# Layernormed depthwise convolution and quantised feed-forward block, both with residuals

A Trainium2 kernel in raw Bass, and a series of changes to it. Each change is traced through the code, then its result is given.

The kernel walks 448 chunks of eight image columns through a software pipeline in which each engine runs its own step function over the same step numbers: a prologue, a loop of 56 steps per trip, and a tail. DVE and ACT normalise a chunk into `images`, PE convolves each finished pair of images, channel by channel, with band matrices that were built during setup, and ACT saves the result back over the images. Pool adds it to `xf`, a ring of seven chunks, and DVE normalises that sum, rounds it to 8 bits and hands it to PE for transposes and two matrix products. ACT moves PSUM results out, DVE adds biases and rounds, Pool adds the second residual, and sp stores the chunk. All order between engines comes from counted semaphores.

## The reference

~~~python
import numpy as np
import jax
import jax.numpy as jnp
def _softmax(x, axis=-1):
    return jax.nn.softmax(x, axis=axis)
def _gelu(x):
    return jax.nn.gelu(x, approximate=True)
def _silu(x):
    return jax.nn.silu(x)
def _sigmoid(x):
    return jax.nn.sigmoid(x)
def _layernorm(x, axis=-1, eps=1e-5):
    m = jnp.mean(x, axis=axis, keepdims=True)
    v = jnp.var(x, axis=axis, keepdims=True)
    return (x - m) / jnp.sqrt(v + eps)
def _scatter_add(tgt, idx, src, axis=0):
    return tgt.at[idx].add(src)
def _segment_sum(src, seg, n):
    return jax.ops.segment_sum(src, seg, n)
kernel_name = 'mk_metaformer_d1_conv_nhwc96_1182cf'
def setup_inputs(seed: int = 0):
    np.random.seed(seed)
    _w = jnp.asarray
    def _rec_inputs():
        import jax
        import jax.numpy as jnp
        _gk = jax.random.key(seed)
        x = 0.0001108 + 1 * jax.random.normal(jax.random.fold_in(_gk, 1), (32, 112, 112, 96), jnp.float32)
        return x
    x = _rec_inputs()
    def _L0_conv_setup():
        import jax, jax.numpy as jnp
        import numpy as np
        CH = 96
        key = jax.random.key(seed)
        x = jax.random.normal(key, (32, 112, 112, CH), dtype=jnp.float32)
        base = jnp.array([[1.0, 0.0, -1.0], [0.0, 1.0, 0.0], [-1.0, 0.0, 1.0]], dtype=jnp.float32)
        kernel = jnp.tile(base[:, :, None, None], (1, 1, 1, CH))
        return {'x': x, 'kernel': kernel}
    _L0_conv_all = _L0_conv_setup()
    _L0_conv_in = {k: v for k, v in _L0_conv_all.items() if k in ('kernel', )}
    del _L0_conv_all
    def _L0_ffn_setup():
        import jax, jax.numpy as jnp
        import numpy as np
        def _float_quantize(x, exp_bits, man_bits):
            bias = 2 ** (exp_bits - 1) - 1
            _, e = jnp.frexp(x)
            e = e - 1
            e = jnp.maximum(e, 1 - bias)
            scale = jnp.exp2((e - man_bits).astype(x.dtype))
            q = jnp.round(x / scale) * scale
            max_val = jnp.asarray((2.0 - 2.0 ** (-man_bits)) * 2.0 ** bias, x.dtype)
            q = jnp.where(jnp.abs(q) > max_val, jnp.sign(q) * jnp.inf, q)
            return jnp.where(x == 0, jnp.zeros_like(x), q)
        EXP_MUL, MAN_MUL = (5, 2)
        EXP_ACC, MAN_ACC = (5, 10)
        q_mul = lambda x: _float_quantize(x, EXP_MUL, MAN_MUL)
        q_acc = lambda x: _float_quantize(x, EXP_ACC, MAN_ACC)
        def _qlinear(x, W, b):
            y = q_acc(jnp.einsum('bsk,nk->bsn', q_mul(x), q_mul(W)))
            return q_acc(y + q_mul(b))
        key = jax.random.key(seed)
        ks = jax.random.split(key, 5)
        n_embd, hidden = (96, 4 * 96)
        B, S = (16, 4096)
        s_in = 1.0 / np.sqrt(n_embd)
        s_h = 1.0 / np.sqrt(hidden)
        return {'x': jax.random.normal(ks[0], (B, S, n_embd), jnp.float32), 'W1': jax.random.normal(ks[1], (hidden, n_embd), jnp.float32) * s_in, 'b1': jax.random.normal(ks[2], (hidden,), jnp.float32) * s_in, 'W2': jax.random.normal(ks[3], (n_embd, hidden), jnp.float32) * s_h, 'b2': jax.random.normal(ks[4], (n_embd,), jnp.float32) * s_h}
    _L0_ffn_all = _L0_ffn_setup()
    _L0_ffn_in = {k: v for k, v in _L0_ffn_all.items() if k in ('W1', 'b1', 'W2', 'b2', )}
    del _L0_ffn_all
    return {
        "x": x,
        "L0_conv_kernel": _L0_conv_in["kernel"],
        "L0_ffn_W1": _L0_ffn_in["W1"],
        "L0_ffn_b1": _L0_ffn_in["b1"],
        "L0_ffn_W2": _L0_ffn_in["W2"],
        "L0_ffn_b2": _L0_ffn_in["b2"],
    }
def reference(x, L0_conv_kernel, L0_ffn_W1, L0_ffn_b1, L0_ffn_W2, L0_ffn_b2):
    import jax
    import jax.numpy as jnp
    def _L0_conv_ref(x, kernel):
        import jax, jax.numpy as jnp
        import numpy as np
        CH = 96
        y = jax.lax.conv_general_dilated(x, kernel, window_strides=(1, 1), padding='SAME', dimension_numbers=('NHWC', 'HWIO', 'NHWC'), feature_group_count=CH)
        return y + x
    def _L0_ffn_ref(x, W1, b1, W2, b2):
        import jax, jax.numpy as jnp
        import numpy as np
        def _float_quantize(x, exp_bits, man_bits):
            bias = 2 ** (exp_bits - 1) - 1
            _, e = jnp.frexp(x)
            e = e - 1
            e = jnp.maximum(e, 1 - bias)
            scale = jnp.exp2((e - man_bits).astype(x.dtype))
            q = jnp.round(x / scale) * scale
            max_val = jnp.asarray((2.0 - 2.0 ** (-man_bits)) * 2.0 ** bias, x.dtype)
            q = jnp.where(jnp.abs(q) > max_val, jnp.sign(q) * jnp.inf, q)
            return jnp.where(x == 0, jnp.zeros_like(x), q)
        EXP_MUL, MAN_MUL = (5, 2)
        EXP_ACC, MAN_ACC = (5, 10)
        q_mul = lambda x: _float_quantize(x, EXP_MUL, MAN_MUL)
        q_acc = lambda x: _float_quantize(x, EXP_ACC, MAN_ACC)
        def _qlinear(x, W, b):
            y = q_acc(jnp.einsum('bsk,nk->bsn', q_mul(x), q_mul(W)))
            return q_acc(y + q_mul(b))
        h = jax.nn.relu(_qlinear(x, W1, b1))
        y = _qlinear(h, W2, b2)
        return y
    def _gn(v, G=32, eps=1e-5):
        B_, H_, W_, C_ = v.shape
        g = v.reshape(B_, H_, W_, G, C_ // G)
        m = jnp.mean(g, axis=(1, 2, 4), keepdims=True)
        s = jnp.var(g, axis=(1, 2, 4), keepdims=True)
        return ((g - m) / jnp.sqrt(s + eps)).reshape(v.shape)
    def _ln_c(v, eps=1e-6):
        m = jnp.mean(v, axis=-1, keepdims=True)
        s = jnp.var(v, axis=-1, keepdims=True)
        return (v - m) / jnp.sqrt(s + eps)
    def _ln_t(v, eps=1e-5):
        m = jnp.mean(v, axis=-1, keepdims=True)
        s = jnp.var(v, axis=-1, keepdims=True)
        return (v - m) / jnp.sqrt(s + eps)
    def _to_tokens(v):
        B_, H_, W_, C_ = v.shape
        return v.reshape(B_, H_ * W_, C_)
    def _from_tokens(t, like):
        return t.reshape(like.shape)
    x = x + _L0_conv_ref(_ln_c(x), L0_conv_kernel)
    t = _to_tokens(x)
    t = t + _L0_ffn_ref(_ln_t(t), L0_ffn_W1, L0_ffn_b1, L0_ffn_W2, L0_ffn_b2)
    x = _from_tokens(t, x)
    return x
_drawn_inputs = setup_inputs
def setup_inputs(seed=0):
    import zlib
    import numpy as np
    out = dict(_drawn_inputs(seed))
    spreads = {}
    factors = {'L0_ffn_b2': 4.08}
    for name, (base, spread) in spreads.items():
        noise = np.random.default_rng([zlib.crc32(name.encode()), seed]).standard_normal(out[name].shape)
        drawn = base * np.exp(spread * noise) if base else spread * noise
        out[name] = jnp.asarray(drawn.astype(out[name].dtype))
    for name, factor in factors.items():
        out[name] = (out[name] * factor).astype(out[name].dtype)
    return out
~~~

## The kernel

This version passes the check below.

~~~python
from contextlib import ExitStack
import concourse.bass as bass
from concourse import mybir
F32 = mybir.dt.float32
F16 = mybir.dt.float16
BF16 = mybir.dt.bfloat16
F8 = mybir.dt.float8e5
I16 = mybir.dt.int16
U16 = mybir.dt.uint16
ALU = mybir.AluOpType
ACT = mybir.ActivationFunctionType
DY = 3
DX = 3
PAIR = 2
CG = 1
TAPS = PAIR * DX
IMGS = 2
CW = 8
HALF = CW // 2
BAND_RING = 3
NORM_RING = 2
FFN_RING = 7
ACT_COLS = 5
EPS_C = 1e-6
EPS_T = 1e-5
ROUND8 = 2.0 ** 31
def metaformer(nc, x, conv_kernel, w1, b1, w2, b2, bands, out):
    B, H, W, C = x.shape
    HID = w1.shape[0]
    P = 128
    J = HID // P
    CHUNKS = W // CW
    UNIT = IMGS * CHUNKS
    GROUPS = C // PAIR
    NB = C * DX
    TOK = CW * H
    assert W % CW == 0 and C % PAIR == 0 and HID % P == 0 and HALF * H <= 512 and PAIR * IMGS * W <= 512
    assert B % IMGS == 0 and 2 * GROUPS % BAND_RING == 0
    assert 2 * UNIT % NORM_RING == 0 and 2 * UNIT % FFN_RING == 0
    with ExitStack() as ctx:
        def sb(name, shape, dt):
            return ctx.enter_context(nc.sbuf_tensor(name, shape, dt))
        def ps(name, shape, dt=F32):
            return ctx.enter_context(nc.psum_tensor(name, shape, dt))
        def sem(name):
            return ctx.enter_context(nc.semaphore(name))
        images = sb("images", [H, 2, IMGS, C, W], F32)
        xf = sb("xf", [P, FFN_RING, CW, C], F32)
        xn = sb("xn", [H, NORM_RING, CW, C], F32)
        band_ring = sb("band_ring", [H, BAND_RING, TAPS, H], F32)
        hid = sb("hid", [P, 2, J * TOK + P - H], F16)
        xt = sb("xt", [P, 2, TOK // 2], U16)
        xq = sb("xq", [H, 2, HALF, P], BF16)
        y = sb("y", [H, 2, CW, C], F16)
        w1t = sb("w1t", [C, HID], F16)
        w2t = sb("w2t", [P, J, C], F16)
        b1q = sb("b1q", [P, J], F32)
        b2q = sb("b2q", [H, C], F16)
        ident = sb("ident", [P, P], BF16)
        stats = sb("stats", [H, 2, 2, CW, 3], F32)
        std = sb("std", [H, 2, 2, CW], F32)
        rstd = sb("rstd", [H, 2, CW], F32)
        neg_mean = sb("neg_mean", [H, 2, CW], F32)
        eps = sb("eps", [H, 2], F32)
        conv_ps = ps("conv_ps", [P, 2, 512])
        hid_ps = ps("hid_ps", [P, 2, 2, 512])
        xt_ps = ps("xt_ps", [P, 1024], BF16)
        y_ps = ps("y_ps", [P, 512])
        rstd_t = xt_ps[0:H, 512:512 + 2 * CW].bitcast(F32)
        xq_8 = xq[:, :, :, :].bitcast(F8).rearrange("p b v (c o) -> p b v c o", o=2)
        xt_8 = xt[:, :, :].bitcast(F8).rearrange("p b (v h o) -> p b v o h", v=HALF, o=2)
        STAGED_FROM = UNIT
        band_stage = images[:, 1, :, :, :].rearrange("p i c w -> p (i c w)")[:, 0:NB // 2 * H] \
            .rearrange("p (g n h) -> p g n h", g=GROUPS // 2, h=H)
        xf_flat = xf[:, :, :, :].rearrange("p r w c -> p (r w c)")
        free = [0]
        def staged(parts, n):
            a = xf_flat[0:parts, free[0]:free[0] + n]
            free[0] += n
            assert free[0] <= FFN_RING * CW * C
            return a
        ones = staged(H, 2 * H)
        PARTS = 3
        part_rows = [slice(32 * k, 32 * k + DY) for k in range(PARTS)]
        KP = 32 * (PARTS - 1) + DY
        shift = staged(KP, H).bitcast(BF16)
        is_centre = staged(KP, 1)
        taps_in = staged(KP, NB)
        taps = staged(KP, NB)
        part = staged(KP, NB).bitcast(BF16)[:, 0:NB]
        taps_16 = staged(KP, NB).bitcast(BF16)[:, 0:NB]
        w1f = staged(P, J * C).rearrange("p (j c) -> p j c", j=J)
        w2f = staged(C, HID)
        w_16 = staged(P, HID).bitcast(BF16)[:, 0:HID]
        w_8 = staged(P, HID).bitcast(F8)[:, 0:HID]
        b1_in = staged(P, J)
        b1_8 = staged(P, J).bitcast(F8)[:, 0:J]
        b2_in = staged(H, C)
        b2_8 = staged(H, C).bitcast(F8)[:, 0:C]
        SETUP_COLS = 2
        SETUPS = H // SETUP_COLS
        band_ps = [bank[0:H, 0:SETUP_COLS * NB // 2] for bank in (conv_ps[:, 0], conv_ps[:, 1], y_ps)]
        w1_in, w2_in, small_in, taps_sem = sem("w1_in"), sem("w2_in"), sem("small_in"), sem("taps_in")
        consts = sem("consts")
        prep = sem("prep")
        w_mm, w_copied = sem("w_mm"), sem("w_copied")
        band_mm = sem("band_mm")
        band_col = [sem("band_col_dve"), sem("band_col_act")]
        bands_out = [sem(f"bands_out{i}") for i in range(2)]
        xn_in = [sem(f"xn_in{i}") for i in range(NORM_RING)]
        xf_in = [sem(f"xf_in{i}") for i in range(FFN_RING)]
        x_out = [sem(f"x_out{i}") for i in range(FFN_RING)]
        band_in = [sem(f"band_in{i}") for i in range(BAND_RING)]
        conv_mm, conv_saved, with_conv = sem("conv_mm"), sem("conv_saved"), sem("with_conv")
        stats_done, std_done, rstd_done, neg_done = sem("stats_done"), sem("std_done"), sem("rstd_done"), sem("neg_done")
        normed = [sem("normed_act"), sem("normed_dve")]
        xq_done, xt_mm, xt_copied = sem("xq_done"), sem("xt_mm"), sem("xt_copied")
        hid_mm, hid_cast, hid_biased, hid_quant = sem("hid_mm"), sem("hid_cast"), sem("hid_biased"), sem("hid_quant")
        y_mm, y_cast, y_biased, summed = sem("y_mm"), sem("y_cast"), sem("y_biased"), sem("summed")
        LOOP = 2 * UNIT
        FFN_AT = UNIT
        CONV_AT = -2
        NORM_AT = -UNIT - 2
        LOOP_AT = FFN_AT + 4
        TOTAL = B * CHUNKS
        LAST = max(0, (TOTAL + NORM_AT - 2 - LOOP_AT) // LOOP)
        END = FFN_AT + TOTAL + 4
        def ffn_in(t):
            return 0 <= t - FFN_AT < TOTAL
        def norm_in(t):
            return 0 <= t - NORM_AT < TOTAL
        def conv_channels(t):
            m, k = divmod(t - CONV_AT, UNIT)
            return range(C * k // UNIT, C * (k + 1) // UNIT) if 0 <= m < B // IMGS else range(0)
        def saved_in(t, lo, hi):
            return [ch // PAIR for ch in conv_channels(t)[lo:hi] if ch % PAIR == PAIR - 1]
        def wait(eng, s, n):
            if not (isinstance(n, int) and n <= 0):
                eng.wait_ge(s, n)
        def chunk_at(e):
            k = e % CHUNKS
            return (e // UNIT) % 2, e // CHUNKS % IMGS, slice(CW * k, CW * k + CW)
        def dma_count(r, e, ring, per=LOOP):
            return (per // ring) * 16 * r + 16 * (e // ring + 1)
        def run(eng, step):
            for c in range(NORM_AT - 1, LOOP_AT):
                step(0, c, c)
            if LAST:
                with eng.Fori(0, LAST) as r:
                    for c in range(LOOP_AT, LOOP_AT + LOOP):
                        step(r, c, c)
            for c in range(LOOP_AT, END - LOOP * LAST):
                step(LAST, c, LOOP * LAST + c)
        with nc.Block() as block:
            @block.gpsimd
            def _(pool):
                for i, v in enumerate((EPS_T, EPS_C)):
                    op = pool.memset(eps[:, i:i + 1], v)
                op.then_inc(consts, 1)
                pool.memset(ones, 1.0).then_inc(consts, 1)
                pool.memset(ident[:, :], 1.0).then_inc(consts, 1)
                pool.memset(shift, 0.0).then_inc(consts, 1)
                pool.memset(taps_16, 0.0).then_inc(consts, 1)
                pool.wait_ge(consts, 5)
                for k, rows in enumerate(part_rows):
                    if k:
                        pool.wait_ge(consts, 5 + 2 * k)
                    pool.affine_select(out=shift[rows, :], in_=ones[rows, :], pattern=[[1, 2 * H]],
                                       compare_op=ALU.is_equal, fill=0.0, base=-(H - 2),
                                       channel_multiplier=-1).then_inc(consts, 1)
                    pool.affine_select(out=is_centre[rows, :], in_=ones[rows, 0:1], pattern=[[1, 1]],
                                       compare_op=ALU.is_equal, fill=0.0, base=1,
                                       channel_multiplier=-1).then_inc(consts, 1)
                pool.wait_ge(consts, 11)
                pool.affine_select(out=ident[:, :], in_=ident[:, :], pattern=[[1, P]], compare_op=ALU.is_equal,
                                   fill=0.0, base=0, channel_multiplier=-1).then_inc(consts, 1)
                pool.memset(xq[:, :, :, C:P], 0.0).then_inc(consts, 1)
                pool.memset(hid[:, :, J * TOK:], 0.0).then_inc(consts, 1)
                def add_conv(r, c):
                    e = c + 2 - FFN_AT
                    b, i, cols = chunk_at(e)
                    if e % UNIT == 0:
                        wait(pool, conv_saved, GROUPS * (2 * r + e // UNIT + 1))
                    pool.wait_ge(xf_in[e % FFN_RING], dma_count(r, e, FFN_RING))
                    x2 = xf[0:H, e % FFN_RING]
                    pool.tensor_tensor(x2, x2, images[:, b, i, :, cols].rearrange("p c w -> p w c"),
                                       ALU.add).then_inc(with_conv, 1)
                def add_ffn(r, c, t):
                    e = c - 3 - FFN_AT
                    if norm_in(t - 1):
                        wait(pool, normed[1], LOOP * r + c - NORM_AT)
                    wait(pool, y_biased, LOOP * r + e + 1)
                    res = xf[0:H, e % FFN_RING]
                    pool.tensor_tensor(res, res, y[:, e % 2], ALU.add).then_inc(summed, CW)
                def step(r, c, t):
                    if ffn_in(t - 3):
                        add_ffn(r, c, t)
                    if ffn_in(t + 2):
                        add_conv(r, c)
                run(pool, step)
            @block.sync
            def _(sp):
                for rows in part_rows:
                    sp.dma_start(taps_in[rows, :].rearrange("p (d c) -> p d c", d=DX),
                                 conv_kernel.rearrange("y x i c -> y x (i c)")).then_inc(taps_sem, 16)
                sp.dma_start(w1f, w1.rearrange("(j p) c -> p j c", p=P)).then_inc(w1_in, 16)
                with nc.allow_non_contiguous_dma(reason="384 biases, once"):
                    sp.dma_start(b1_in[:, :], b1.rearrange("(j p) -> p j", p=P)).then_inc(small_in, 16)
                sp.dma_start(b2_in, b2.rearrange("(a c) -> a c", a=1).broadcast_to([H, C])).then_inc(small_in, 16)
                sp.dma_start(w2f, w2).then_inc(w2_in, 16)
                def chunk_of(dram, r, e):
                    n, cols = e // CHUNKS, chunk_at(e)[2]
                    if isinstance(r, int):
                        return dram[2 * IMGS * r + n, :, cols, :]
                    return dram[bass.ds(2 * IMGS * r + n, 1), :, cols, :].rearrange("b h w c -> (b h) w c")
                def step(r, c, t):
                    if norm_in(t + 1):
                        e = c + 1 - NORM_AT
                        for s in normed:
                            wait(sp, s, LOOP * r + e - NORM_RING + 1)
                        sp.dma_start(xn[:, e % NORM_RING], chunk_of(x, r, e)).then_inc(xn_in[e % NORM_RING], 16)
                    if ffn_in(t + 3):
                        e = c + 3 - FFN_AT
                        wait(sp, x_out[e % FFN_RING], dma_count(r, e - FFN_RING, FFN_RING))
                    if ffn_in(t - 3):
                        e = c - 3 - FFN_AT
                        wait(sp, summed, CW * (LOOP * r + e + 1))
                        sp.dma_start(chunk_of(out, r, e), xf[0:H, e % FFN_RING]).then_inc(x_out[e % FFN_RING], 16)
                    if ffn_in(t + 3):
                        e = c + 3 - FFN_AT
                        sp.dma_start(xf[0:H, e % FFN_RING], chunk_of(x, r, e)).then_inc(xf_in[e % FFN_RING], 16)
                    for ch in conv_channels(t + 1):
                        if ch % PAIR == 0:
                            n = GROUPS * ((c + 1 - CONV_AT) // UNIT) + ch // PAIR
                            wait(sp, conv_mm, 2 * GROUPS * r + n - BAND_RING + 1)
                            sp.dma_start(band_ring[:, n % BAND_RING], bands[ch // PAIR]) \
                                .then_inc(band_in[n % BAND_RING], 16)
                first = NORM_AT - 1
                for half in range(2):
                    for c in range(first, first + 2):
                        step(0, c, c)
                    first += 2
                    for s in band_col:
                        sp.wait_ge(s, SETUPS // 2 * (half + 1))
                    lo = GROUPS // 2 * half
                    sp.dma_start(bands[lo:lo + GROUPS // 2].rearrange("g h n k -> h g n k"), band_stage) \
                        .then_inc(bands_out[half], 16)
                for c in range(first, LOOP_AT):
                    if c == CONV_AT - 1:
                        for s in bands_out:
                            sp.wait_ge(s, 16)
                    step(0, c, c)
                if LAST:
                    with sp.Fori(0, LAST) as r:
                        for c in range(LOOP_AT, LOOP_AT + LOOP):
                            step(r, c, c)
                for c in range(LOOP_AT, END - LOOP * LAST):
                    step(LAST, c, LOOP * LAST + c)
                for i in range(FFN_RING):
                    sp.wait_ge(x_out[i], dma_count(0, TOTAL - 1 - (TOTAL - 1 - i) % FFN_RING, FFN_RING))
            @block.tensor
            def _(pe):
                pe.wait_ge(consts, 14)
                pe.wait_ge(prep, 2)
                for j in range(J):
                    mm = pe.matmul(hid_ps[0:C, 0, 0, P * j:P * j + P], w_16[:, C * j:C * j + C], ident[:, :],
                                   start=True, stop=True)
                mm.then_inc(w_mm, 1)
                pe.wait_ge(prep, 4)
                for j in range(J):
                    mm = pe.matmul(hid_ps[:, 1, 0, C * j:C * j + C], w_16[0:C, P * j:P * j + P], ident[0:C, 0:C],
                                   start=True, stop=True)
                mm.then_inc(w_mm, 1)
                pe.wait_ge(prep, 31)
                for n in range(2 * SETUPS):
                    half, i = divmod(n, SETUPS)
                    if n >= 3:
                        pe.wait_ge(band_col[(n - 3) % 2], (n - 3) // 2 + 1)
                    for a in range(SETUP_COLS):
                        h = SETUP_COLS * i + a
                        mm = pe.matmul(band_ps[n % 3][:, NB // 2 * a:NB // 2 * (a + 1)],
                                       shift[:, H - 1 - h:2 * H - 1 - h],
                                       taps_16[:, NB // 2 * half:NB // 2 * (half + 1)], start=True, stop=True)
                    mm.then_inc(band_mm, 1)
                pe.wait_ge(w_copied, 2)
                for s in band_col:
                    pe.wait_ge(s, SETUPS)
                def to_channels(r, c):
                    e = c - FFN_AT
                    wait(pe, xq_done, LOOP * r + e + 1)
                    wait(pe, xt_copied, LOOP * r + e)
                    for v in range(HALF):
                        mm = pe.matmul(xt_ps[:, H * v:H * v + H], xq[:, c % 2, v, :], ident[0:H, 0:H],
                                       start=True, stop=True, is_transpose=True)
                    mm.then_inc(xt_mm, 1)
                def ffn1_free(r, c, j):
                    if j == 0:
                        wait(pe, xt_copied, LOOP * r + c - FFN_AT + 1)
                    wait(pe, hid_cast, J * (LOOP * r + c - FFN_AT) + max(0, j - 1))
                def ffn1(r, c, j):
                    k = (J * (c - FFN_AT) + j) % 2
                    for u in range(2):
                        mm = pe.matmul(hid_ps[:, k, u, 0:HALF * H], w1t[:, P * j:P * j + P],
                                       xt_8[0:C, c % 2, HALF // 2 * u:HALF // 2 * (u + 1)], start=True, stop=True)
                    mm.then_inc(hid_mm, 1)
                def ffn2(r, c, u):
                    n = 2 * (LOOP * r + c - FFN_AT) + u
                    if u == 0:
                        wait(pe, hid_quant, LOOP * r + c - FFN_AT + 1)
                    wait(pe, y_cast, n)
                    for w in range(HALF):
                        tok = (HALF * u + w) * H
                        for j in range(J):
                            mm = pe.matmul(y_ps[:, C * w:C * w + C], hid[:, c % 2, TOK * j + tok:TOK * j + tok + P],
                                           w2t[:, j, :], start=(j == 0), stop=(j == J - 1))
                    mm.then_inc(y_mm, 1)
                def conv(r, c, ch, next_waits):
                    m = (c - CONV_AT) // UNIT
                    g, i = divmod(ch, PAIR)
                    n = GROUPS * m + g
                    if i == 0:
                        if g == 0:
                            for s in normed:
                                wait(pe, s, LOOP * r + UNIT * (m + 1))
                        wait(pe, conv_saved, 2 * GROUPS * r + n - 1)
                        pe.wait_ge(band_in[n % BAND_RING], dma_count(r, n, BAND_RING, 2 * GROUPS))
                    dst = conv_ps[0:H, n % 2, IMGS * W * i:IMGS * W * (i + 1)].rearrange("p (m w) -> p m w", m=IMGS)
                    for dx in (1, 0, 2):
                        if dx == 2 and next_waits:
                            next_waits()
                        lo, hi = max(0, 1 - dx), min(W, W + 1 - dx)
                        mm = pe.matmul(dst[:, :, lo:hi], band_ring[:, n % BAND_RING, PAIR * dx + i, :],
                                       images[:, m % 2, :, ch, lo + dx - 1:hi + dx - 1], start=(dx == 1),
                                       stop=(dx == 2), skip_group_check=True)
                    if i == PAIR - 1:
                        mm.then_inc(conv_mm, 1)
                def convs(r, c, t, lo, hi, next_waits=None):
                    chans = conv_channels(t)[lo:hi]
                    for ch in chans:
                        conv(r, c, ch, next_waits if ch == chans[-1] else None)
                    if next_waits and not len(chans):
                        next_waits()
                def step(r, c, t):
                    now, before = ffn_in(t), ffn_in(t - 1)
                    if now:
                        to_channels(r, c)
                    convs(r, c, t, 0, 1, (lambda: ffn1_free(r, c, 0)) if now else None)
                    if now:
                        ffn1(r, c, 0)
                        ffn1(r, c, 1)
                    convs(r, c, t, 1, 3, (lambda: ffn1_free(r, c, 2)) if now else None)
                    if now:
                        ffn1(r, c, 2)
                    if before:
                        ffn2(r, c - 1, 0)
                    convs(r, c, t, 3, C)
                    if before:
                        ffn2(r, c - 1, 1)
                run(pe, step)
            @block.scalar
            def _(act):
                act.wait_ge(w_mm, 1)
                nc.scalar.activation(w1t[:, :], hid_ps[0:C, 0, 0, 0:HID], ACT.Identity).then_inc(w_copied, 1)
                act.wait_ge(w_mm, 2)
                nc.scalar.activation(w2t[:, :, :], hid_ps[:, 1, 0, 0:J * C].rearrange("p (j c) -> p j c", j=J),
                                     ACT.Identity).then_inc(w_copied, 1)
                for n in range(1, 2 * SETUPS, 2):
                    i = n % SETUPS
                    act.wait_ge(band_mm, n + 1)
                    if n == SETUPS + 1:
                        act.wait_ge(bands_out[0], 16)
                    nc.scalar.activation(band_stage[:, :, :, SETUP_COLS * i:SETUP_COLS * (i + 1)],
                                         band_ps[n % 3].rearrange("p (h g n) -> p g n h", h=SETUP_COLS, n=TAPS),
                                         ACT.Identity).then_inc(band_col[1], 1)
                def copy_xt(r, c):
                    e = c - FFN_AT
                    wait(act, xt_mm, LOOP * r + e + 1)
                    nc.scalar.activation(xt[:, c % 2], xt_ps[:, 0:TOK // 2].bitcast(U16),
                                         ACT.Identity).then_inc(xt_copied, 1)
                def cast_hid(r, c, j):
                    k = (J * (c - FFN_AT) + j) % 2
                    wait(act, hid_mm, J * (LOOP * r + c - FFN_AT) + j + 1)
                    if j == 0:
                        wait(act, y_mm, 2 * (LOOP * r + c - FFN_AT) - 2)
                    nc.scalar.activation(hid[:, c % 2, TOK * j:TOK * (j + 1)].rearrange("p (u n) -> p u n", u=2),
                                         hid_ps[:, k, :, 0:HALF * H], ACT.Identity).then_inc(hid_cast, 1)
                def cast_y(r, c, u):
                    n = 2 * (LOOP * r + c - FFN_AT) + u
                    wait(act, y_mm, n + 1)
                    if u == 0:
                        wait(act, summed, CW * (LOOP * r + c - FFN_AT - 1))
                    nc.scalar.activation(y[:, c % 2, HALF * u:HALF * u + HALF, :],
                                         y_ps[0:H, 0:HALF * C].rearrange("p (w c) -> p w c", c=C),
                                         ACT.Identity).then_inc(y_cast, 1)
                def normalise(r, c):
                    e = c - NORM_AT
                    b, i, cols = chunk_at(e)
                    wait(act, neg_done, LOOP * r + e + 1)
                    wait(act, with_conv, LOOP * r + e - LOOP + 1)
                    if e == STAGED_FROM:
                        for s in bands_out:
                            act.wait_ge(s, 16)
                    for w in range(ACT_COLS):
                        op = nc.scalar.activation(images[:, b, i, :, cols.start + w], xn[:, e % NORM_RING, w, :],
                                                  ACT.Identity, bias=neg_mean[:, c % 2, w:w + 1],
                                                  scale=rstd[:, c % 2, w:w + 1])
                    op.then_inc(normed[0], 1)
                def save_conv(r, c, t, lo, hi):
                    m = (c - CONV_AT) // UNIT
                    for g in saved_in(t, lo, hi):
                        n = GROUPS * m + g
                        wait(act, conv_mm, 2 * GROUPS * r + n + 1)
                        nc.scalar.activation(
                            images[:, m % 2, :, PAIR * g:PAIR * (g + 1), :].rearrange("p i c w -> p c i w"),
                            conv_ps[0:H, n % 2, 0:PAIR * IMGS * W].rearrange("p (c i w) -> p c i w", c=PAIR,
                                                                             i=IMGS),
                            ACT.Identity).then_inc(conv_saved, 1)
                def deviation(r, c, t):
                    wait(act, stats_done, LOOP * r + c - NORM_AT + 1)
                    for i, there in enumerate((ffn_in(t + 1), norm_in(t))):
                        if there:
                            op = nc.scalar.activation(std[:, c % 2, i, :], stats[:, c % 2, i, :, 2], ACT.Sqrt,
                                                      bias=eps[:, i:i + 1], scale=1.0 / C)
                    op.then_inc(std_done, 1)
                def step(r, c, t):
                    now, before, norm = ffn_in(t), ffn_in(t - 1), norm_in(t)
                    if ffn_in(t + 1) or norm:
                        deviation(r, c, t)
                    if now:
                        copy_xt(r, c)
                    save_conv(r, c - 1, t - 1, 3, C)
                    if now:
                        cast_hid(r, c, 0)
                    save_conv(r, c, t, 0, 1)
                    if now:
                        cast_hid(r, c, 1)
                    save_conv(r, c, t, 1, 3)
                    if before:
                        cast_y(r, c - 1, 0)
                    if now:
                        cast_hid(r, c, 2)
                    if norm:
                        normalise(r, c)
                    if before:
                        cast_y(r, c - 1, 1)
                run(act, step)
            @block.vector
            def _(dve):
                dve.wait_ge(w1_in, 16)
                dve.tensor_copy(w_8[:, 0:J * C], w1f.rearrange("p j c -> p (j c)"),
                                saturate=False).then_inc(prep, 1)
                dve.wait_ge(prep, 1)
                dve.tensor_copy(w_16[:, 0:J * C], w_8[:, 0:J * C]).then_inc(prep, 1)
                dve.wait_ge(w_mm, 1)
                dve.wait_ge(w2_in, 16)
                dve.tensor_copy(w_8[0:C, :], w2f, saturate=False).then_inc(prep, 1)
                dve.wait_ge(prep, 3)
                dve.tensor_copy(w_16[0:C, :], w_8[0:C, :]).then_inc(prep, 1)
                dve.wait_ge(taps_sem, 16 * PARTS)
                dve.wait_ge(consts, 14)
                for rows in part_rows:
                    tv = taps[rows, :].rearrange("p (g d i) -> p d g i", d=DX, i=PAIR)
                    ti = taps_in[rows, :].rearrange("p (d g i) -> p d g i", d=DX, i=PAIR)
                    lo = GROUPS // 2
                    for d in range(DX):
                        for half in range(2):
                            gs = slice(lo * half, lo * (half + 1))
                            if d == 1:
                                op = dve.tensor_scalar(tv[:, d, gs], ti[:, d, gs], is_centre[rows, :], None, ALU.add)
                            else:
                                op = dve.tensor_copy(tv[:, d, gs], ti[:, d, gs])
                            op.then_inc(prep, 1)
                steps = 4 + 2 * DX * PARTS
                for k in range(PARTS):
                    dve.wait_ge(prep, steps)
                    for rows in part_rows[k:]:
                        dst = taps_16 if rows is part_rows[k] else part
                        dve.tensor_copy(dst[rows, :], taps[rows, :]).then_inc(prep, 1)
                        steps += 1
                    dve.wait_ge(prep, steps)
                    for rows in part_rows[k + 1:]:
                        dve.tensor_tensor(taps[rows, :], taps[rows, :], part[rows, :], ALU.subtract).then_inc(prep, 1)
                        steps += 1
                dve.wait_ge(small_in, 32)
                dve.tensor_copy(b1_8[:, :], b1_in[:, :], saturate=False).then_inc(prep, 1)
                dve.tensor_copy(b2_8, b2_in, saturate=False).then_inc(prep, 1)
                dve.wait_ge(prep, 33)
                dve.tensor_copy(b1q[:, :], b1_8[:, :]).then_inc(prep, 1)
                dve.tensor_copy(b2q[:, :], b2_8).then_inc(prep, 1)
                for n in range(0, 2 * SETUPS, 2):
                    i = n % SETUPS
                    dve.wait_ge(band_mm, n + 1)
                    if n == SETUPS:
                        dve.wait_ge(bands_out[0], 16)
                    dve.tensor_copy(band_stage[:, :, :, SETUP_COLS * i:SETUP_COLS * (i + 1)],
                                    band_ps[n % 3].rearrange("p (h g n) -> p g n h", h=SETUP_COLS, n=TAPS)) \
                        .then_inc(band_col[0], 1)
                def add_bias(r, c, j):
                    n = J * (LOOP * r + c - FFN_AT) + j
                    wait(dve, hid_cast, n + 1)
                    part_j = hid[:, c % 2, TOK * j:TOK * (j + 1)]
                    dve.tensor_scalar(part_j, part_j, b1q[:, j:j + 1], None, ALU.add).then_inc(hid_biased, 1)
                def quantise(r, c):
                    n = LOOP * r + c - FFN_AT
                    wait(dve, hid_biased, J * n + J)
                    bits = hid[:, c % 2, 0:J * TOK]
                    dve.tensor_scalar(bits.bitcast(U16), bits.bitcast(I16), ROUND8, -ROUND8, ALU.add,
                                      ALU.add).then_inc(hid_quant, 1)
                def moments(i, c, src):
                    for w in range(0, CW, 2):
                        op = dve.bn_stats(stats[:, c % 2, i, w:w + 2, :].rearrange("p w s -> p (w s)"),
                                          src[:, w:w + 2, :].rearrange("p w c -> p c w"))
                    return op
                def statistics(r, c, t):
                    if norm_in(t):
                        e = c - NORM_AT
                        wait(dve, normed[0], LOOP * r + e - 1)
                        wait(dve, normed[1], LOOP * r + e - 1)
                        dve.wait_ge(xn_in[e % NORM_RING], dma_count(r, e, NORM_RING))
                        op = moments(1, c, xn[:, e % NORM_RING])
                    if ffn_in(t + 1):
                        e = c + 1 - FFN_AT
                        wait(dve, with_conv, LOOP * r + e + 1)
                        wait(dve, xq_done, LOOP * r + e - 1)
                        op = moments(0, c, xf[0:H, e % FFN_RING])
                    op.then_inc(stats_done, 1)
                def add_y_bias(r, c):
                    wait(dve, y_cast, 2 * (LOOP * r + c - FFN_AT) + 2)
                    dve.tensor_tensor(y[:, c % 2], y[:, c % 2], b2q[:, :].unsqueeze(1).broadcast_to([H, CW, C]),
                                      ALU.add).then_inc(y_biased, 1)
                def invert(r, c, t):
                    k = LOOP * r + c - NORM_AT
                    if ffn_in(t + 1):
                        wait(dve, xt_copied, LOOP * r + c - FFN_AT + 1 if ffn_in(t) else 0)
                    wait(dve, std_done, k + 1)
                    if ffn_in(t + 1):
                        op = dve.reciprocal(rstd_t, std[:, c % 2, 0])
                    if norm_in(t):
                        op = dve.reciprocal(rstd[:, c % 2], std[:, c % 2, 1])
                    op.then_inc(rstd_done, 1)
                    dve.wait_ge(rstd_done, k + 1)
                    if norm_in(t):
                        dve.scalar_tensor_tensor(out=neg_mean[:, c % 2, :], in0=stats[:, c % 2, 1, :, 1], scalar=-1.0,
                                                 in1=rstd[:, c % 2], op0=ALU.mult, op1=ALU.mult) \
                            .then_inc(neg_done, 1)
                def scale(r, c):
                    e = c - FFN_AT
                    for w in range(CW):
                        op = dve.scalar_tensor_tensor(
                            out=xq_8[:, c % 2, w // 2, 0:C, w % 2], in0=xf[0:H, e % FFN_RING, w, :],
                            scalar=stats[:, (c - 1) % 2, 0, w, 1:2], in1=rstd_t[:, w:w + 1].broadcast_to([H, C]),
                            op0=ALU.subtract, op1=ALU.mult, saturate=False)
                    op.then_inc(xq_done, 1)
                def normalise(r, c):
                    e = c - NORM_AT
                    b, i, cols = chunk_at(e)
                    wait(dve, with_conv, LOOP * r + e - LOOP + 1)
                    if e == STAGED_FROM:
                        for s in bands_out:
                            dve.wait_ge(s, 16)
                    for w in range(ACT_COLS, CW):
                        op = dve.tensor_scalar(images[:, b, i, :, cols.start + w], xn[:, e % NORM_RING, w, :],
                                               stats[:, c % 2, 1, w, 1:2], rstd[:, c % 2, w:w + 1],
                                               ALU.subtract, ALU.mult)
                    op.then_inc(normed[1], 1)
                def step(r, c, t):
                    now, before, after, norm = ffn_in(t), ffn_in(t - 1), ffn_in(t + 1), norm_in(t)
                    if after or norm:
                        statistics(r, c, t)
                    if now:
                        scale(r, c)
                    if before:
                        for j in range(J):
                            add_bias(r, c - 1, j)
                        quantise(r, c - 1)
                    if after or norm:
                        invert(r, c, t)
                    if ffn_in(t - 2):
                        add_y_bias(r, c - 2)
                    if norm:
                        normalise(r, c)
                run(dve, step)
_INS = ["x", "L0_conv_kernel", "L0_ffn_W1", "L0_ffn_b1", "L0_ffn_W2", "L0_ffn_b2"]
def kernel(**inputs):
    import numpy as np
    import concourse.bacc as bacc
    from concourse.bass_utils import run_bass_kernel_spmd
    nc = bacc.Bacc("TRN2", target_bir_lowering=False, num_devices=1,
                   dynamic_dma_scratch_size=1024)
    arrays, args = {}, []
    for name in _INS:
        a = np.ascontiguousarray(inputs[name])
        arrays[f"in_{name}"] = a
        args.append(nc.dram_tensor(f"in_{name}", a.shape, mybir.dt.from_np(a.dtype), kind="ExternalInput").ap())
    H, C = inputs["x"].shape[1], inputs["x"].shape[3]
    bands = nc.dram_tensor("bands", (C // CG // 2, H, TAPS * CG, H), F32, kind="Internal").ap()
    out = nc.dram_tensor("out", inputs["x"].shape, F32, kind="ExternalOutput").ap()
    metaformer(nc, *args, bands, out)
    r = run_bass_kernel_spmd(nc, [arrays], core_ids=[0])
    return r.results[0]["out"]
~~~

## The check

Each version is built for the chip and then run in the instruction-level simulator with its race detector on. The run must end, and the outputs must be finite and agree with the reference within bounds. A version can fail by a data race (a PSUM bank conflict among them), a semaphore race, a deadlock, NaN or inf, wrong values, a read of memory that it has not written, or a refusal by the build. The simulator fills memory that was never written with NaN and refuses most reads of bytes that still belong to an earlier tile.

## Change 1, to the kernel above

~~~diff
--- before.py
+++ after.py
@@ -121,10 +121,10 @@
         FFN_AT = UNIT
         CONV_AT = -2
         NORM_AT = -UNIT - 2
-        LOOP_AT = FFN_AT + 4
+        LOOP_AT = FFN_AT + 5
         TOTAL = B * CHUNKS
         LAST = max(0, (TOTAL + NORM_AT - 2 - LOOP_AT) // LOOP)
-        END = FFN_AT + TOTAL + 4
+        END = FFN_AT + TOTAL + 5
         def ffn_in(t):
             return 0 <= t - FFN_AT < TOTAL
         def norm_in(t):
@@ -176,27 +176,27 @@
                                    fill=0.0, base=0, channel_multiplier=-1).then_inc(consts, 1)
                 pool.memset(xq[:, :, :, C:P], 0.0).then_inc(consts, 1)
                 pool.memset(hid[:, :, J * TOK:], 0.0).then_inc(consts, 1)
-                def add_conv(r, c):
+                def add_conv(r, c, t):
                     e = c + 2 - FFN_AT
                     b, i, cols = chunk_at(e)
                     if e % UNIT == 0:
                         wait(pool, conv_saved, GROUPS * (2 * r + e // UNIT + 1))
+                    if norm_in(t - 1):
+                        wait(pool, normed[1], LOOP * r + c - NORM_AT)
                     pool.wait_ge(xf_in[e % FFN_RING], dma_count(r, e, FFN_RING))
                     x2 = xf[0:H, e % FFN_RING]
                     pool.tensor_tensor(x2, x2, images[:, b, i, :, cols].rearrange("p c w -> p w c"),
                                        ALU.add).then_inc(with_conv, 1)
-                def add_ffn(r, c, t):
+                def add_ffn(r, c):
                     e = c - 3 - FFN_AT
-                    if norm_in(t - 1):
-                        wait(pool, normed[1], LOOP * r + c - NORM_AT)
                     wait(pool, y_biased, LOOP * r + e + 1)
                     res = xf[0:H, e % FFN_RING]
                     pool.tensor_tensor(res, res, y[:, e % 2], ALU.add).then_inc(summed, CW)
                 def step(r, c, t):
+                    if ffn_in(t + 2):
+                        add_conv(r, c, t)
                     if ffn_in(t - 3):
-                        add_ffn(r, c, t)
-                    if ffn_in(t + 2):
-                        add_conv(r, c)
+                        add_ffn(r, c)
                 run(pool, step)
             @block.sync
             def _(sp):
@@ -222,8 +222,8 @@
                     if ffn_in(t + 3):
                         e = c + 3 - FFN_AT
                         wait(sp, x_out[e % FFN_RING], dma_count(r, e - FFN_RING, FFN_RING))
-                    if ffn_in(t - 3):
-                        e = c - 3 - FFN_AT
+                    if ffn_in(t - 4):
+                        e = c - 4 - FFN_AT
                         wait(sp, summed, CW * (LOOP * r + e + 1))
                         sp.dma_start(chunk_of(out, r, e), xf[0:H, e % FFN_RING]).then_inc(x_out[e % FFN_RING], 16)
                     if ffn_in(t + 3):
~~~

The change puts add_conv ahead of add_ffn in each Pool step, moves the normed[1] wait into add_conv, stores each output chunk one step later, and extends LOOP_AT and END by one. Two things are to be checked: whether add_conv's wait on normed[1] can always be met before with_conv is needed, and whether each x_out wait in sp counts only stores issued earlier in its program order.

In Pool step c, `wait(pool, normed[1], LOOP * r + c - NORM_AT)` asks for c+30. DVE's `normalise` adds one per step from step -30, so step c-1 supplies that count. That call waits for `with_conv` of c-26, which Pool's `add_conv` reached in its own step c-1. Each wait goes back to an earlier Pool step, so this place closes no circle.

In sp step c, the load is for chunk c-25, and `wait(sp, x_out[e % FFN_RING], dma_count(r, e - FFN_RING, FFN_RING))` needs the store of chunk c-32, because the ring has 7 slots. The store now sits under `if ffn_in(t - 4):` with `e = c - 4 - FFN_AT`, which is chunk c-32, below that wait in the same step.

At step 32 the load is chunk 7 in slot 0, and `dma_count(0, 0, 7)` is 16. `x_out[0]` is 0, and the first store that could raise it is chunk 0, next in sp's own order. sp never passes. Pool's `add_conv` for chunk 7 then lacks `xf_in[0]` at 32, DVE's `normalise` lacks `with_conv` at 8, and the pipeline stops.

Verdict: it deadlocks.

Result: the version deadlocked.

~~~text
DeadlockException: Deadlock detected!
simulate(): machine quiescent with 17 timeline(s) still parked — deadlock:
  Core 0: SP waits for an instruction of its own.
  The program has branches, so an instruction said to be still to come may never run.
  Core 0: SP is stuck at I-1453 (EventSemaphore, just before kernel.py:228): x_out0 (Sem122) is 0 and must be >= 16. SP I-1454 (DMACopy, kernel.py:228) would add 16, but comes 1 instruction after this wait, on the same engine; 23 more instructions would add to it.
  Core 0: PL is stuck at I-112 (TensorTensor, kernel.py:188): xf_in0 (Sem115) is 16 and must be >= 32. SP I-1455 (DMACopy, kernel.py:231) would add 16, but comes 2 instructions after I-1453, where SP is stuck; 22 more instructions would add to it.
  Core 0: DVE is stuck at I-21917 (TensorScalarPtr, kernel.py:562): with_conv (S
~~~

## Change 2, to the kernel above

~~~diff
--- before.py
+++ after.py
@@ -176,27 +176,26 @@
                                    fill=0.0, base=0, channel_multiplier=-1).then_inc(consts, 1)
                 pool.memset(xq[:, :, :, C:P], 0.0).then_inc(consts, 1)
                 pool.memset(hid[:, :, J * TOK:], 0.0).then_inc(consts, 1)
-                def add_conv(r, c):
+                def add_conv(r, c, t):
                     e = c + 2 - FFN_AT
                     b, i, cols = chunk_at(e)
                     if e % UNIT == 0:
                         wait(pool, conv_saved, GROUPS * (2 * r + e // UNIT + 1))
+                    if ffn_in(t - 1):
+                        wait(pool, hid_biased, J * (LOOP * r + c - FFN_AT))
                     pool.wait_ge(xf_in[e % FFN_RING], dma_count(r, e, FFN_RING))
                     x2 = xf[0:H, e % FFN_RING]
-                    pool.tensor_tensor(x2, x2, images[:, b, i, :, cols].rearrange("p c w -> p w c"),
-                                       ALU.add).then_inc(with_conv, 1)
-                def add_ffn(r, c, t):
-                    e = c - 3 - FFN_AT
-                    if norm_in(t - 1):
-                        wait(pool, normed[1], LOOP * r + c - NORM_AT)
+                    pool.tensor_tensor(x2, x2, images[:, b, i, :, cols].rearrange("p c w -> p w c"), ALU.add).then_inc(with_conv, 1)
+                def add_ffn(r, c):
+                    e = c - FFN_AT
                     wait(pool, y_biased, LOOP * r + e + 1)
                     res = xf[0:H, e % FFN_RING]
-                    pool.tensor_tensor(res, res, y[:, e % 2], ALU.add).then_inc(summed, CW)
+                    pool.tensor_tensor(res, res, y[:, c % 2], ALU.add).then_inc(summed, CW)
                 def step(r, c, t):
-                    if ffn_in(t - 3):
-                        add_ffn(r, c, t)
                     if ffn_in(t + 2):
-                        add_conv(r, c)
+                        add_conv(r, c, t)
+                    if ffn_in(t - 2):
+                        add_ffn(r, c - 2)
                 run(pool, step)
             @block.sync
             def _(sp):
@@ -424,13 +423,13 @@
                     op.then_inc(std_done, 1)
                 def step(r, c, t):
                     now, before, norm = ffn_in(t), ffn_in(t - 1), norm_in(t)
+                    if now:
+                        copy_xt(r, c)
+                    save_conv(r, c - 1, t - 1, 3, C)
+                    if now:
+                        cast_hid(r, c, 0)
                     if ffn_in(t + 1) or norm:
                         deviation(r, c, t)
-                    if now:
-                        copy_xt(r, c)
-                    save_conv(r, c - 1, t - 1, 3, C)
-                    if now:
-                        cast_hid(r, c, 0)
                     save_conv(r, c, t, 0, 1)
                     if now:
                         cast_hid(r, c, 1)
@@ -544,11 +543,11 @@
                                                  in1=rstd[:, c % 2], op0=ALU.mult, op1=ALU.mult) \
                             .then_inc(neg_done, 1)
                 def scale(r, c):
-                    e = c - FFN_AT
+                    e = c + 1 - FFN_AT
                     for w in range(CW):
                         op = dve.scalar_tensor_tensor(
-                            out=xq_8[:, c % 2, w // 2, 0:C, w % 2], in0=xf[0:H, e % FFN_RING, w, :],
-                            scalar=stats[:, (c - 1) % 2, 0, w, 1:2], in1=rstd_t[:, w:w + 1].broadcast_to([H, C]),
+                            out=xq_8[:, (c + 1) % 2, w // 2, 0:C, w % 2], in0=xf[0:H, e % FFN_RING, w, :],
+                            scalar=stats[:, c % 2, 0, w, 1:2], in1=rstd_t[:, w:w + 1].broadcast_to([H, C]),
                             op0=ALU.subtract, op1=ALU.mult, saturate=False)
                     op.then_inc(xq_done, 1)
                 def normalise(r, c):
@@ -565,20 +564,23 @@
                     op.then_inc(normed[1], 1)
                 def step(r, c, t):
                     now, before, after, norm = ffn_in(t), ffn_in(t - 1), ffn_in(t + 1), norm_in(t)
+                    if before:
+                        add_bias(r, c - 1, 2)
                     if after or norm:
                         statistics(r, c, t)
-                    if now:
-                        scale(r, c)
                     if before:
-                        for j in range(J):
-                            add_bias(r, c - 1, j)
                         quantise(r, c - 1)
                     if after or norm:
                         invert(r, c, t)
                     if ffn_in(t - 2):
                         add_y_bias(r, c - 2)
+                    if after:
+                        scale(r, c)
                     if norm:
                         normalise(r, c)
+                    if now:
+                        add_bias(r, c, 0)
+                        add_bias(r, c, 1)
                 run(dve, step)
 _INS = ["x", "L0_conv_kernel", "L0_ffn_W1", "L0_ffn_b1", "L0_ffn_W2", "L0_ffn_b2"]
 def kernel(**inputs):
~~~

The change moves scale, two add_bias calls and add_ffn one step earlier, puts add_conv ahead of add_ffn behind a hid_biased wait, and places deviation after the first cast_hid. Two things are to be checked: whether the reordered waits among Pool, ACT and DVE form no cycle, and whether rstd_t, stats and xq keep each chunk's values until their last reader is done.

Pool's `add_conv` in step c waits for `hid_biased` of 3(c-28). `add_bias(r, c - 1, 2)`, first in DVE step c, completes that count and waits only for `hid_cast`, from ACT step c-1. `statistics` needs `with_conv` of c-26, from Pool step c-1. ACT reaches `deviation` after `copy_xt` and `cast_hid`, whose transposes need `xq_done` of c-27, raised in DVE step c-1. `invert` then takes `std_done` and `xt_copied` from ACT step c. `add_y_bias` needs `y_cast` from ACT step c-1 and releases `add_ffn`. Both `normalise` functions need `with_conv` of c-25, which that `add_conv` gives ahead of `add_ffn`. Each of these waits is met in an earlier step or by an entry ahead of it in this one, so no cycle forms.

`scale` in step c handles chunk c-27. `rstd_t` shares the bank of `xt_ps`; `invert` writes it after `xt_copied` reaches c-27, and the next transposes wait for `xq_done` of c-26, raised by `scale`'s last instruction. `stats[:, c % 2, 0]` is rewritten in step c+2, behind that same count. `xq` slot (c+1)%2 last held chunk c-29, whose transposes precede that `xt_copied`; `to_channels` in step c+1 reads the same slot.

Verdict: it passes the check.

Result: the version passed the check.

## Change 3, on top of change 2

~~~diff
--- before.py
+++ after.py
@@ -20,7 +20,7 @@
 BAND_RING = 3
 NORM_RING = 2
 FFN_RING = 7
-ACT_COLS = 5
+ACT_COLS = 4
 EPS_C = 1e-6
 EPS_T = 1e-5
 ROUND8 = 2.0 ** 31
@@ -423,6 +423,8 @@
                     op.then_inc(std_done, 1)
                 def step(r, c, t):
                     now, before, norm = ffn_in(t), ffn_in(t - 1), norm_in(t)
+                    if ffn_in(t + 1) or norm:
+                        deviation(r, c, t)
                     if now:
                         copy_xt(r, c)
                     save_conv(r, c - 1, t - 1, 3, C)
~~~

The change lowers ACT_COLS from 5 to 4 and adds a deviation call at the top of the ACT step, keeping the later call. Two things are to be checked: whether the two normalise functions together write every column of a chunk in images exactly once, and whether std_done reaches the count that invert waits for only after std holds that step's values.

ACT's `normalise` runs `for w in range(ACT_COLS):`, columns 0 to 3, and DVE's runs `for w in range(ACT_COLS, CW):`, columns 4 to 7. Each of the eight columns of a chunk is written once, so the first place holds.

At step -30 only `norm` is true, so nothing is issued on ACT between the two `deviation` calls. Each writes `std[:, 0, 1, :]`, and each waits for `stats_done` of 1, which a single `statistics` satisfies for both. No semaphore lies between the two writes of the same eight values per partition. The Trainium skill's page "ScalarE: Activation LUTs" states that back-to-back ACTIVATEs overlap, so issue order does not finish the first before the second. This is an unsynchronised write after write.

A second fault follows from it: `std_done` now rises by two per step. At step -29 `invert` waits for 2, which step -30 alone has already supplied, so the reciprocal can read `std[:, 1, 1]` before it is written. The double write comes first, in the first step that calls `deviation`; its values are equal, while the early read would harm a chip too.

Verdict: it fails with a data race.

Result: the version failed with a data race.

~~~text
RaceCondition: Single-core race (core 0)
WRITE(std) without proper synchronization with prior op WRITE(std) which is Activation instruction #59, but this WRITE is only synchronized with Activation instructions through #56.
Prior Instruction I-14664 : ACT Activation wait:S[stats_done]>=1 out=[dt.float32@std_set+8:[[32, 112], [1, 8]]] in=[dt.float32@stats_set+26:[[96, 112], [3, 8]], dt.float32@eps_set+1:[[2, 112], [1, 1]], 0.010416666666666666, 0] func=ActivationFunctionType.Sqrt  update:S[std_done]++1
Current Instruction I-14666 : ACT Activation wait:S[stats_done]>=1 out=[dt.float32@std_set+8:[[32, 112], [1, 8]]] in=[dt.float32@stats_set+26:[[96, 112], [3, 8]], dt.float32@eps_set+1:[[2, 112], [1, 1]], 0.010416666666666666, 0] func=ActivationFunctionType.Sqrt  update:S[std_done]++1
~~~

## Change 4, to the kernel above

~~~diff
--- before.py
+++ after.py
@@ -121,10 +121,10 @@
         FFN_AT = UNIT
         CONV_AT = -2
         NORM_AT = -UNIT - 2
-        LOOP_AT = FFN_AT + 4
+        LOOP_AT = FFN_AT + 5
         TOTAL = B * CHUNKS
         LAST = max(0, (TOTAL + NORM_AT - 2 - LOOP_AT) // LOOP)
-        END = FFN_AT + TOTAL + 4
+        END = FFN_AT + TOTAL + 5
         def ffn_in(t):
             return 0 <= t - FFN_AT < TOTAL
         def norm_in(t):
@@ -176,27 +176,27 @@
                                    fill=0.0, base=0, channel_multiplier=-1).then_inc(consts, 1)
                 pool.memset(xq[:, :, :, C:P], 0.0).then_inc(consts, 1)
                 pool.memset(hid[:, :, J * TOK:], 0.0).then_inc(consts, 1)
-                def add_conv(r, c):
+                def add_conv(r, c, t):
                     e = c + 2 - FFN_AT
                     b, i, cols = chunk_at(e)
                     if e % UNIT == 0:
                         wait(pool, conv_saved, GROUPS * (2 * r + e // UNIT + 1))
+                    if norm_in(t - 1):
+                        wait(pool, normed[1], LOOP * r + c - NORM_AT)
                     pool.wait_ge(xf_in[e % FFN_RING], dma_count(r, e, FFN_RING))
                     x2 = xf[0:H, e % FFN_RING]
                     pool.tensor_tensor(x2, x2, images[:, b, i, :, cols].rearrange("p c w -> p w c"),
                                        ALU.add).then_inc(with_conv, 1)
-                def add_ffn(r, c, t):
+                def add_ffn(r, c):
                     e = c - 3 - FFN_AT
-                    if norm_in(t - 1):
-                        wait(pool, normed[1], LOOP * r + c - NORM_AT)
                     wait(pool, y_biased, LOOP * r + e + 1)
                     res = xf[0:H, e % FFN_RING]
                     pool.tensor_tensor(res, res, y[:, e % 2], ALU.add).then_inc(summed, CW)
                 def step(r, c, t):
+                    if ffn_in(t + 2):
+                        add_conv(r, c, t)
                     if ffn_in(t - 3):
-                        add_ffn(r, c, t)
-                    if ffn_in(t + 2):
-                        add_conv(r, c)
+                        add_ffn(r, c)
                 run(pool, step)
             @block.sync
             def _(sp):
~~~

The change runs add_conv before add_ffn in each Pool step, moves the normed[1] wait into add_conv, and raises LOOP_AT and END by one, leaving the output store's step unchanged. Two things are to be checked: whether summed still reaches the counts that cast_y and sp wait for when add_conv first waits on conv_saved, and whether add_conv's normed[1] wait forms no cycle with normalise's with_conv wait.

In Pool step c, `add_conv` takes chunk c-26 and `add_ffn` takes chunk c-31. Take c = 54 in the first trip: `add_conv` waits for `conv_saved` of 96. The last of those groups is convolved in PE step 53 and saved by `save_conv(r, c - 1, t - 1, 3, C)` in ACT step 54, ahead of `cast_y`. ACT gets that far on `with_conv` of 28 and `summed` of 184, both from Pool step 53. `add_conv` then passes, `add_ffn` sums chunk 23, and `summed` reaches 192, which `cast_y` and sp's store await. The input that `add_conv` needs, chunk 28, was loaded in sp step 53, so sp's wait holds nothing back.

`normed[1]` must reach c+30, which DVE's `normalise` supplies in step c-1. That call waits for `with_conv` of c-26, given in Pool step c-1, so no wait returns to Pool step c. `add_ffn` is still ordered by `y_biased`, which follows DVE's reads of that `xf` slot. With `LOOP_AT` 33, `LAST` stays 6, and the extra step 480 meets no condition.

Verdict: it passes the check.

Result: the version passed the check.
